# A change to a kernel

A Trainium2 kernel in raw Bass. Each change is traced through the code before it is run; then its result is given, and at the end why.

## The inputs

The reference program's inputs, by name, type and shape:

~~~text
L0_attn_x: float32 [8, 1024, 128]
L0_attn_q_w: float32 [128, 128]
L0_attn_k_w: float32 [128, 128]
L0_attn_v_w: float32 [128, 128]
L0_attn_out_w: float32 [128, 128]
L0_attn_out_b: float32 [128]
L0_ffn_w1_w: float32 [512, 128]
L0_ffn_w1_s: float32 [512]
L0_ffn_w2_w: float32 [512, 128]
L0_ffn_w2_s: float32 [512]
L0_ffn_h1_w: float32 [512, 512]
L0_ffn_h1_s: float32 [512]
L0_ffn_h2_w: float32 [512, 512]
L0_ffn_h2_s: float32 [512]
L0_ffn_w3_w: float32 [128, 512]
L0_ffn_w3_s: float32 [128]
L1_attn_qk: float32 [128, 128]
L1_attn_ov: float32 [128, 128]
L1_ffn_ln_gamma: float32 [128]
L1_ffn_ln_beta: float32 [128]
L1_ffn_mu: float32 [128, 16, 16]
L1_ffn_scale: float32 [1]
L1_ffn_w1: float32 [16, 128, 32]
L1_ffn_b1: float32 [16, 32]
L1_ffn_w2: float32 [16, 32, 128]
L1_ffn_b2: float32 [16, 128]
~~~

## The kernel

This version passes the check below. Parts that the changes do not touch are left out, as marked.

~~~python
from contextlib import ExitStack
import concourse.bass as bass
from concourse import mybir
F32 = mybir.dt.float32
F32R = mybir.dt.float32r
ALU = mybir.AluOpType
ACT = mybir.ActivationFunctionType
AX_X = mybir.AxisListType.X
P = 128
B = 8
S = 1024
D = 128
NT = S // P
TT = B * NT
CH = 512
HID = 512
MC = HID // P
H = 16
HD = D // H
G = 4
NG = H // G
KBLK = 64
NKB = S // KBLK
QT = CH // P
UNITS = 2 * NG
SCALE0 = float(HD) ** -0.5
LN_EPS = 1e-5
def wait(eng, sem, value):
    if not (isinstance(value, int) and value <= 0):
        eng.wait_ge(sem, value)
def make_identity(nc, ctx, ident, ident_done):
    block = ctx.enter_context(nc.Block())
    @block.gpsimd
    def _(pool):
        pool.memset(ident[:, :], 0.0).then_inc(ident_done, 1)
        pool.wait_ge(ident_done, 1)
        pool.affine_select(out=ident[:, :], in_=ident[:, :], compare_op=ALU.not_equal, fill=1.0, base=0,
                           pattern=[[-1, P]], channel_multiplier=1).then_inc(ident_done, 1)
def head_attention(nc, t, ident, X, scr, loads):
    with ExitStack() as ctx:
        def sb(name, shape, dt=F32):
            return ctx.enter_context(nc.sbuf_tensor(name, shape, dt))
        def sem(name):
            return ctx.enter_context(nc.semaphore(name))
        TILES = G * QT
        LEAD = TILES // 2
        NBLK = 1 + NKB // 2
        PIECES = 6
        ROWS = 34
        q_scr, k_scr, z_scr, o_scr, s_scr, d_scr, r_scr = (scr[n] for n in ("q", "k", "z", "o", "s", "d", "r"))
        w = [sb(f"w_{n}", [P, D]) for n in "qkv"]
        xt = X[:, 0:NT, :].rearrange("p t d -> p (t d)")
        raw = X[:, NT:3 * NT, :].rearrange("p (o t) d -> p o (t d)", o=2)
        v_in = X[:, 3 * NT:4 * NT, :]
        stage = [X[:, (4 + 2 * o) * NT:(6 + 2 * o) * NT, :].rearrange("p (a t) d -> p a (t d)", a=2) for o in range(2)]
        q_st = [sb(f"q_stack{g}", [P, 2, S], F32R) for g in range(NG)]
        k_st = [sb(f"k_stack{g}", [P, 2, S], F32R) for g in range(NG)]
        v_pad = [sb(f"v_pad{i}", [P, NT, G, 32]) for i in range(2)]
        prob = sb("prob", [P, 2, G, CH])
        blk_max = sb("blk_max", [P, 2, G, QT, NBLK])
        first_max, row_max = sb("first_max", [P, 2, G, QT]), sb("row_max", [P, 2, G, QT])
        max_parts = sb("max_parts", [P, QT, P])
        maxT = [sb(f"maxT{i}", [P, CH]) for i in range(2)]
        zeros, minus = sb("zeros", [P, NT, G, HD]), sb("minus", [P, NT * G * HD])
        oT = sb("oT", [P, CH])
        sums, corr = sb("sums", [P, P]), sb("corr", [P, P])
# ... lines 67 to 79 stand in the diff
        x_loaded, w_loaded = sem("x_loaded"), sem("w_loaded")
        projected, piece_copied = sem("projected"), sem("piece_copied")
        part_hi, part_lo = sem("part_hi"), sem("part_lo")
        q_stored, k_stored, z_stored = sem("q_stored"), sem("k_stored"), sem("z_stored")
        first_stored = [sem(f"first_stored{g}") for g in range(NG)]
        stack_loaded = [sem(f"stack_loaded{g}") for g in range(NG)]
        const_set, ones_loaded, pads_set, v_padded = sem("const_set_a"), sem("ones_loaded"), sem("pads_set"), sem("v_padded")
        max_scored, max_taken, first_done, max_done = sem("max_scored"), sem("max_taken"), sem("first_done"), sem("max_done")
        max_hi, max_split, max_turned, max_copied = sem("max_hi"), sem("max_split"), sem("max_turned"), sem("max_copied")
        max_placed, diff_kept = sem("max_placed"), [sem(f"diff_kept{i}") for i in range(2)]
        scored, exp_done, pv_done = sem("scored"), sem("exp_done"), sem("pv_done")
        acc_copied, o_kept, sums_kept = sem("acc_copied"), sem("o_kept"), sem("sums_kept")
        den_loaded, corr_done, den_done, den_stored = sem("den_loaded"), sem("corr_done"), sem("den_done"), sem("den_stored")
        summed = sem("summed")
        block = ctx.enter_context(nc.Block())
        def each_batch(eng, body):
            body(0, True, False)
            for b in range(1, B - 1):
                body(b, False, False)
            body(B - 1, False, True)
        def head_rows(h):
            return slice(64 * (h % 2), 64 * (h % 2) + ROWS)
        @block.sync
        def _(sp):
            def load_x(n):
                wait(sp, projected, n * PIECES)
                sp.dma_start(xt[:, :], t["xT"][:, bass.ds(n * S, S)]).then_inc(x_loaded, 16)
            def store_q(n):
                sp.wait_ge(part_lo, n * 2 + 1)
                sp.dma_start(q_scr[n].rearrange("p (r a) s -> p r (a s)", r=2),
                             stage[0][:, :, :].rearrange("p a s -> p (a s)").unsqueeze(1).to_broadcast([P, 2, 2 * S])
                             ).then_inc(q_stored, 16)
            def store_k(n):
                sp.wait_ge(part_lo, n * 2 + 2)
                for r in range(2):
                    sp.dma_start(k_scr[n].rearrange("p (a r) s -> p r a s", r=2)[:, r, :, :],
                                 stage[1][:, :, :]).then_inc(k_stored, 16)
            def store_first(o, g):
                sp.wait_ge(part_lo, o + 1)
                rows = slice(g * G * HD, (g + 1) * G * HD)
                for r in range(2):
                    dst = (q_scr[0, rows, 2 * r:2 * r + 2, :], k_scr[0, rows, :, :].rearrange("p (a r) s -> p r a s", r=2)[:, r, :, :])[o]
                    sp.dma_start(dst, stage[o][rows, :, :]).then_inc(first_stored[g], 16)
            def load_stacks(n, g):
                if n == 0:
                    sp.wait_ge(first_stored[g], 4 * 16)
                else:
                    sp.wait_ge(q_stored, n * 16)
                    sp.wait_ge(k_stored, n * 32)
                for tiles, src in ((q_st, q_scr), (k_st, k_scr)):
                    four = src[n, g * G * HD:(g + 1) * G * HD, :, :].rearrange("(p e d) j s -> e (d j) p s", p=2, e=2)
                    for e in range(2):
                        sp.dma_start(tiles[g][64 * e:64 * e + 32, :, :].bitcast(F32), four[e]).then_inc(stack_loaded[g], 16)
                for e in range(2):
                    sp.dma_start(q_st[g][64 * e + 32:64 * e + ROWS, :, :].bitcast(F32), z_scr[0]).then_inc(stack_loaded[g], 16)
            def place_max(b, unit, u):
                g, part = u % UNITS // 2, u % 2
                sp.wait_ge(max_copied, unit + 1)
                if u == UNITS:
                    for kept in diff_kept:
                        sp.wait_ge(kept, b * (UNITS * 8) + UNITS * 8)
                for e in range(2):
                    sp.dma_start(q_st[g][64 * e + 32:64 * e + ROWS, :, part * CH:(part + 1) * CH].bitcast(F32),
                                 maxT[u % 2][32 * e:32 * e + 4, :]).then_inc(max_placed, 16)
                sp.dma_start(d_scr[b + u // UNITS, g * G:(g + 1) * G, part * CH:(part + 1) * CH],
                             maxT[u % 2][64:64 + G, :]).then_inc(diff_kept[u % 2], 16)
            def keep_output(n, unit, v):
                g, part = v // 2, v % 2
                sp.wait_ge(acc_copied, unit + 1)
                sp.dma_start(s_scr.rearrange("b h s -> (b h) s")[bass.ds(n * H + g * G, G), part * CH:(part + 1) * CH], oT[HD:P:32, :]).then_inc(sums_kept, 16)
                for h in range(G):
                    sp.dma_start(o_scr[n, (g * G + h) * HD:(g * G + h + 1) * HD, part * CH:(part + 1) * CH],
                                 oT[32 * h:32 * h + HD, :]).then_inc(o_kept, 16)
            def load_denominators(n):
                sp.wait_ge(sums_kept, n * (UNITS * 16) + UNITS * 16)
                wait(sp, den_stored, n * 16)
                for tile, src in ((sums, s_scr), (corr, d_scr)):
                    sp.dma_start(tile[:, :], src.rearrange("b h (a c) -> (b h a) c", c=P)[bass.ds(n * P, P), :]).then_inc(den_loaded, 16)
            def store_denominators(n):
                sp.wait_ge(den_done, n + 1)
                sp.dma_start(r_scr.rearrange("b h (a c) -> (b h a) c", c=P)[bass.ds(n * P, P), :], sums[:, :]).then_inc(den_stored, 16)
            load_x(0)
            for tile, src in zip(w, (t["wqT"], t["wkT"], t["wvT"])):
                sp.dma_start(tile[:, :], src).then_inc(w_loaded, 16)
            sp.wait_ge(const_set, 2)
            for i, tile in enumerate((zeros[0:16, :, :, :].rearrange("p a b c -> p (a b c)"), minus[0:16, :])):
                sp.dma_start(z_scr[i].rearrange("r a (c s) -> (r a c) s", c=4), tile).then_inc(z_stored, 16)
            sp.wait_ge(z_stored, 32)
            for g in range(NG):
                for e in range(2):
                    sp.dma_start(k_st[g][64 * e + 32:64 * e + ROWS, :, :].bitcast(F32), z_scr[1]).then_inc(ones_loaded, 16)
            for o in range(2):
                store_first(o, 0)
            load_stacks(0, 0)
            for o in range(2):
                store_first(o, 1)
            load_stacks(0, 1)
# ... lines 177 to 182 stand in the diff
            def batch(b, first, last):
# ... lines 184 to 190 stand in the diff
                        load_stacks(b + (g + 2) // NG, (g + 2) % NG)
                    if u == 1 and not first:
                        load_denominators(b - 1)
                    if not (first and u == 0):
                        keep_output(b if u > 0 else b - 1, unit - 1, (u - 1) % UNITS)
                    if u == 3 and not first:
                        store_denominators(b - 1)
                    if not (last and u == UNITS - 1):
                        place_max(b, unit + 1, u + 1)
                    if u == 2 and not last:
                        store_q(b + 1)
                        store_k(b + 1)
            each_batch(sp, batch)
            keep_output(B - 1, B * UNITS - 1, UNITS - 1)
            for kept in diff_kept:
                sp.wait_ge(kept, B * UNITS * 8)
            load_denominators(B - 1)
            store_denominators(B - 1)
            sp.wait_ge(o_kept, B * UNITS * G * 16)
            sp.wait_ge(den_stored, B * 16)
            sp.wait_ge(loads[0][2], len(loads) * 16)
        @block.gpsimd
        def _(pool):
            pool.memset(zeros[:, :, :, :], 0.0).then_inc(const_set, 1)
            pool.memset(minus[:, :], -1.0).then_inc(const_set, 1)
            pool.memset(max_parts[:, :, :], 0.0).then_inc(const_set, 1)
            pool.memset(v_pad[0][:, :, :, :], 0.0).then_inc(const_set, 1)
            pool.memset(v_pad[1][:, :, :, :], 0.0).then_inc(const_set, 1)
            pool.wait_ge(const_set, 5)
            for i in range(2):
                pool.memset(v_pad[i][P - KBLK:P, NT - 1, :, HD:HD + 1], 1.0).then_inc(pads_set, 1)
            pool.wait_ge(pads_set, 2)
            def split_piece(n, o):
                pool.wait_ge(piece_copied, n * PIECES + (2 * o + 2))
                for g in range(NG if n == 1 else 0):
                    pool.wait_ge(first_stored[g], 4 * 16)
                wait(pool, (q_stored, k_stored)[o], (n - 1) * (16, 32)[o])
                pool.tensor_tensor(stage[o][:, 0, :].bitcast(F32R), raw[:, o, :], zeros[:, 0, 0, 0:1].to_broadcast([P, S]),
                                   ALU.add).then_inc(part_hi, 1)
                pool.wait_ge(part_hi, n * 2 + (o + 1))
                pool.tensor_tensor(stage[o][:, 1, :].bitcast(F32R), raw[:, o, :], stage[o][:, 0, :],
                                   ALU.subtract).then_inc(part_lo, 1)
            def pad_values(n, g, group):
                pool.wait_ge(piece_copied, n * PIECES + PIECES)
                wait(pool, pv_done, (group - 1) * (2 * NT))
                pool.tensor_tensor(v_pad[g % 2][:, :, :, 0:HD],
                                   v_in[:, :, g * G * HD:(g + 1) * G * HD].rearrange("p t (h d) -> p t h d", d=HD),
                                   zeros[:, :, :, :], ALU.add).then_inc(v_padded, 1)
            def split_max(unit, u):
                parts = max_parts[:, :, :].rearrange("p q (e r) -> p e q r", r=32)
                tops = row_max[:, u % 2, :, :].rearrange("p (a e) q -> p e q a", e=2)
                flat = zeros[:, 0, :, :].rearrange("p e (q a) -> p e q a", a=2)[:, 0:2, :, :]
                wait(pool, max_turned, unit)
                pool.wait_ge(max_done, unit + 1)
                pool.tensor_tensor(parts[:, 0:2, :, 0:2].bitcast(F32R), tops, flat, ALU.add).then_inc(max_hi, 1)
                pool.tensor_tensor(max_parts[:, :, 64:64 + G].rearrange("p q h -> p h q"), first_max[:, u % 2, :, :],
                                   row_max[:, u % 2, :, :], ALU.subtract).then_inc(max_split, 1)
                pool.wait_ge(max_hi, unit + 1)
                pool.tensor_tensor(parts[:, 0:2, :, 2:4], tops, parts[:, 0:2, :, 0:2], ALU.subtract).then_inc(max_split, 1)
            pad_values(0, 0, 0)
            split_max(0, 0)
            def batch(b, first, last):
                for u in range(UNITS):
                    unit = b * UNITS + u
                    if u % 2 == 0 and not (last and u == UNITS - 2):
                        g = u // 2 + 1
                        pad_values(b + g // NG, g % NG, b * NG + g)
                    if not (last and u == UNITS - 1):
                        split_max(unit + 1, u + 1)
                    if u in (1, 2) and not last:
                        split_piece(b + 1, u - 1)
            each_batch(pool, batch)
        @block.vector
        def _(dve):
            def max_tile(unit, u, s):
                pair, q, half = s // (2 * QT), s // 2 % QT, s % 2
                heads = slice(2 * pair, 2 * pair + 2)
                dve.wait_ge(max_scored, unit * TILES + (s + 1))
                if half == 0:
                    dve.tensor_reduce(blk_max[:, u % 2, heads, q, 0], max_ps[half][:, :].rearrange("p (e k) -> p e k", e=2),
                                      AX_X, ALU.max).then_inc(max_taken, 1)
                else:
                    dve.tensor_reduce(blk_max[:, u % 2, heads, q, 1:NBLK],
                                      max_ps[half][:, :].rearrange("p (e n k) -> p e n k", e=2, k=KBLK),
                                      AX_X, ALU.max).then_inc(max_taken, 1)
            def row_maxima(unit, u):
                wait(dve, max_split, unit * 2 - 2)
                dve.wait_ge(max_taken, unit * TILES + TILES)
                dve.tensor_reduce(first_max[:, u % 2, :, :], blk_max[:, u % 2, :, :, 0:NBLK - 1], AX_X, ALU.max).then_inc(first_done, 1)
                dve.wait_ge(first_done, unit + 1)
                dve.tensor_tensor(row_max[:, u % 2, :, :], first_max[:, u % 2, :, :], blk_max[:, u % 2, :, :, NBLK - 1],
                                  ALU.max).then_inc(max_done, 1)
            def copy_acc(unit):
                dve.wait_ge(pv_done, unit * NT + NT)
                wait(dve, o_kept, unit * (G * 16))
                wait(dve, sums_kept, unit * 16)
                dve.tensor_copy(oT[:, :], acc[:, :]).then_inc(acc_copied, 1)
            def denominators(n):
                dve.wait_ge(corr_done, n + 1)
                dve.scalar_tensor_tensor(sums[:, :], corr[:, :], 1.0, sums[:, :], ALU.add, ALU.mult).then_inc(summed, 1)
                dve.wait_ge(summed, n + 1)
                dve.reciprocal(sums[:, :], sums[:, :]).then_inc(den_done, 1)
            for o in range(2):
                dve.wait_ge(piece_copied, 2 * o + 2)
                dve.tensor_copy(stage[o][:, 0, :].bitcast(F32R), raw[:, o, :]).then_inc(part_hi, 1)
                dve.wait_ge(part_hi, o + 1)
                dve.tensor_tensor(stage[o][:, 1, :].bitcast(F32R), raw[:, o, :], stage[o][:, 0, :],
                                  ALU.subtract).then_inc(part_lo, 1)
            for s in range(TILES):
                max_tile(0, 0, s)
            row_maxima(0, 0)
            for s in range(LEAD):
                max_tile(1, 1, s)
            def batch(b, first, last):
                for u in range(UNITS):
                    unit = b * UNITS + u
                    for i in range(TILES):
                        ahead, s = 1 + (i + LEAD) // TILES, (i + LEAD) % TILES
                        if not (last and u + ahead >= UNITS):
                            max_tile(unit + ahead, u + ahead, s)
                            if s == TILES - 1:
                                row_maxima(unit + ahead, u + ahead)
                        if i == 1 and not (first and u == 0):
                            copy_acc(unit - 1)
                        if u == 2 and i == 4 and not first:
                            denominators(b - 1)
            each_batch(dve, batch)
            copy_acc(B * UNITS - 1)
            denominators(B - 1)
        @block.scalar
        def _(act):
            def copy_piece(n, j, src):
                act.wait_ge(projected, n * PIECES + (j + 1))
                c = j % 2
                if j < 4:
                    wait(act, part_lo, n * 2 - 2 + j // 2 + 1)
                    act.activation(raw[:, j // 2, c * CH:(c + 1) * CH], src, ACT.Copy).then_inc(piece_copied, 1)
                else:
                    wait(act, v_padded, n * NG)
                    act.activation(v_in[:, c * QT:(c + 1) * QT, :].rearrange("p a b -> p (a b)"), src,
                                   ACT.Copy).then_inc(piece_copied, 1)
            def copy_max(unit, u):
                act.wait_ge(max_turned, unit + 1)
                wait(act, diff_kept[u % 2], (unit - u % 2) * 8)
                act.activation(maxT[u % 2][:, :], ring[bank_of(("n", 0))][:, :], ACT.Copy).then_inc(max_copied, 1)
            def correct(n):
                act.wait_ge(den_loaded, n * 32 + 32)
                act.activation(corr[:, :], corr[:, :], ACT.Exp, scale=SCALE0).then_inc(corr_done, 1)
            for j in range(4):
                copy_piece(0, j, max_ps[j // 2][:, j % 2 * CH:(j % 2 + 1) * CH])
# ... lines 341 to 346 stand in the diff
                    for tile in range(NT):
                        tiles = b * (UNITS * NT) + (u * NT + tile)
                        wait(act, pv_done, tiles - 1)
                        for h in range(G):
                            act.wait_ge(scored, b * (UNITS * NT * G) + ((u * NT + tile) * G + h + 1))
                            act.activation(prob[:, tile % 2, h, :], ring[bank_of(("s", tile * G + h))][:, :], ACT.Exp,
                                           scale=SCALE0).then_inc(exp_done, 1)
                        if tile == 4 and not (last and u == UNITS - 1):
                            copy_max(unit + 1, u + 1)
                        if tile == 7 and u == 1 and not first:
# ... lines 357 to 364 stand in the diff
        def _(pe):
            def wait_bank(turn, b, u, last):
                unit = b * UNITS + u
                k, back = TURNS.index(turn), 0
                while True:
                    k -= len(ring)
                    if k < 0:
                        k, back = k + len(TURNS), back + 1
                    kind, n = TURNS[k]
# ... lines 374 to 380 stand in the diff
                    wait(pe, exp_done, (unit - back) * (NT * G) + (n + 1))
# ... lines 382 to 388 stand in the diff
                    pe.wait_ge(x_loaded, n * 16 + 16)
                if j < 4:
                    mm = pe.matmul(dst, w[j // 2][:, :], xt[:, c * CH:(c + 1) * CH], start=True, stop=True)
                else:
                    for i in range(QT):
                        mm = pe.matmul(dst[:, i * D:(i + 1) * D], xt[:, (c * QT + i) * P:(c * QT + i + 1) * P], w[2][:, :],
                                       start=True, stop=True)
                mm.then_inc(projected, 1)
            def max_pair(n, unit, u, s):
                g, part = u % UNITS // 2, u % 2
                pair, q, half = s // (2 * QT), s // 2 % QT, s % 2
                if s == 0 and part == 0:
                    pe.wait_ge(stack_loaded[g], n * 96 + 96)
                wait(pe, max_taken, unit * TILES + (s - 1))
                q0 = part * CH + q * P
                for e in range(2):
                    rows = head_rows(2 * pair + e)
                    mm = pe.matmul(max_ps[half][:, e * CH:(e + 1) * CH], q_st[g][rows, pair, q0:q0 + P],
                                   k_st[g][rows, pair, half * CH:(half + 1) * CH], start=True, stop=True)
                mm.then_inc(max_scored, 1)
            def score_tile(b, u, tile, h, last):
                g, part = u // 2, u % 2
                turn = ("s", tile * G + h)
                rows = head_rows(h)
                wait_bank(turn, b, u, last)
                pe.matmul(ring[bank_of(turn)][:, :], k_st[g][rows, h // 2, tile * P:(tile + 1) * P],
                          q_st[g][rows, h // 2, part * CH:(part + 1) * CH], start=True, stop=True).then_inc(scored, 1)
            def values(b, unit, u, tile, half):
                g = u % UNITS // 2
                cols = slice(half * (CH // 2), (half + 1) * (CH // 2))
                if tile == 0 and half == 0:
                    wait(pe, acc_copied, unit)
                    if u % 2 == 0:
                        pe.wait_ge(v_padded, b * NG + (g + 1))
                pe.wait_ge(exp_done, b * (UNITS * NT * G) + ((u * NT + tile) * G + G))
                for h in range(G):
                    mm = pe.matmul(acc[32 * h:32 * h + 32, cols], v_pad[g % 2][:, tile, h, :], prob[:, tile % 2, h, cols],
                                   start=(tile == 0 and half == 0), stop=(tile == NT - 1 and half == 1), skip_group_check=True)
                if half == 1:
                    mm.then_inc(pv_done, 1)
            def turn_max(unit):
                pe.wait_ge(max_split, unit * 2 + 2)
                bank = ring[bank_of(("n", 0))]
                for q in range(QT):
                    mm = pe.transpose(bank[:, q * P:(q + 1) * P], max_parts[:, q, :], ident[:, :])
                mm.then_inc(max_turned, 1)
            pe.wait_ge(w_loaded, 3 * 16)
            for j in range(4):
                project(0, j, max_ps[j // 2][:, j % 2 * CH:(j % 2 + 1) * CH])
            for j in range(4, PIECES):
                project(0, j, ring[j % 2][:, :])
            pe.wait_ge(piece_copied, PIECES)
            pe.wait_ge(ones_loaded, 8 * 16)
            for s in range(TILES):
                max_pair(0, 0, 0, s)
            for s in range(2):
                max_pair(0, 1, 1, s)
            pe.wait_ge(const_set, 5)
# ... lines 447 to 452 stand in the diff
                    pe.wait_ge(max_placed, (unit + 1) * 32)
                    for tile in range(NT):
                        def ahead_max(h):
                            i = 2 * tile + h
                            ahead, s = 1 + (i + LEAD) // TILES, (i + LEAD) % TILES
                            if not (last and u + ahead >= UNITS):
                                max_pair(b + (u + ahead) // UNITS, unit + ahead, u + ahead, s)
                        def values_before(half):
                            if tile > 0:
# ... lines 462 to 483 stand in the diff
def norm_apply(dve, src, stats, moments, rstd, dst, sems, count, tiles=QT):
    dve.wait_ge(sems["rstd"], count + 1)
    for j in range(tiles):
        op = dve.tensor_scalar(dst(j), src[:, j, :], moments[:, j, 0:1], rstd[:, j:j + 1], ALU.subtract, ALU.mult)
    return op
def norm_stats(dve, src, stats, moments, sems, count, tiles=QT):
    for j in range(tiles):
        dve.bn_stats(stats[:, j, :], src[:, j, :]).then_inc(sems["stats"], 1)
    dve.wait_ge(sems["stats"], count * tiles + tiles)
    dve.memset(moments[:, tiles, 0:1], 0.0)
    for j in range(tiles):
        dve.bn_aggr(moments[:, j, :], stats[:, j, :]).then_inc(sems["moments"], 1)
def norm_rstd(pool, moments, var_eps, rstd, eps, half, sems, count, tiles=QT):
    pool.wait_ge(sems["moments"], count * tiles + tiles)
    wait(pool, sems["used"], count)
    pool.tensor_tensor(var_eps[:, :], moments[:, 0:tiles, 1], eps[:, :], ALU.add).then_inc(sems["var"], 1)
    pool.wait_ge(sems["var"], count + 1)
    pool.tensor_tensor(rstd[:, :], var_eps[:, :], half[:, :], ALU.pow).then_inc(sems["rstd"], 1)
def gated_mlp(nc, ident, t, W, o_scr, r_scr, X):
    with ExitStack() as ctx:
        def sb(name, shape, dt=F32):
            return ctx.enter_context(nc.sbuf_tensor(name, shape, dt))
        def sem(name):
            return ctx.enter_context(nc.semaphore(name))
        wo, w1, w2, h1, h2, w3, s3, bias = (W[n] for n in ("wo", "w1", "w2", "h1", "h2", "w3", "s3", "bias"))
        scales = {n: W[n] for n in ("s1", "s2", "g1", "g2")}
        x_in = [sb(f"x_in{i}", [P, QT, D]) for i in range(2)]
        xb, pre = sb("xb", [P, QT, D]), sb("pre", [P, QT, D])
        inv, o_in = ([sb(f"{n}{i}", [P, CH]) for i in range(2)] for n in ("inv", "o_in"))
        x1 = [sb(f"x1_{i}", [P, QT, D]) for i in range(2)]
        oT, x1T = sb("oT_c", [P, CH]), sb("x1T", [P, CH])
        silu = sb("silu", [P, 2, CH])
        gated, hid1, hid2 = (sb(n, [P, MC, CH]) for n in ("gated", "hid1", "hid2"))
        post = sb("post", [P, QT, D])
        const = {n: sb(f"c_{n}", [P, QT]) for n in ("eps", "half")}
        ln = {k: dict(stats=sb(f"stats_{k}", [P, QT, 6]), moments=sb(f"moments_{k}", [P, QT + 1, 2]),
                      var=sb(f"var_{k}", [P, QT]), rstd=sb(f"rstd_{k}", [P, QT]),
                      sems={n: sem(f"{k}_{n}") for n in ("stats", "moments", "var", "rstd", "used")})
              for k in ("front", "back")}
        ring = [ctx.enter_context(nc.psum_tensor(f"ring{i}", [P, CH], F32)) for i in range(4)]
        turn, proj, down = (ctx.enter_context(nc.psum_tensor(n, [P, CH], F32)) for n in ("turn_c", "proj_c", "down_c"))
        const_set = sem("const_set")
        inv_loaded = [sem(f"inv_loaded{i}") for i in range(2)]
        x_loaded = [sem(f"x_in_loaded{i}") for i in range(2)]
        xb_done, oT_done, projected = (sem(n) for n in ("xb_done", "oT_done", "projected2"))
        pre_done, x1_done, x1_turned, x1T_done = (sem(n) for n in ("pre_done", "x1_done", "x1_turned", "x1T_done"))
        ab_done, silu_done, gated_done, hid_done, gelu_done = (sem(n) for n in ("ab_done", "silu_done", "gated_done", "hid_done", "gelu_done"))
        down_done, scaled, post_done, x2_done = (sem(n) for n in ("down_done", "scaled", "post_done", "x2_done"))
        block = ctx.enter_context(nc.Block())
        N = B * 2
        def each_pair(eng, body):
            body(0, True, False)
            for b in range(1, B - 1):
                body(b, False, False)
            body(B - 1, False, True)
        @block.sync
        def _(sp):
            def load_x(c, par):
                wait(sp, xb_done, c - 1)
                sp.dma_start(x_in[par][:, :, :],
                             t["x"].rearrange("b (t p) d -> p (b t) d", p=P)[:, bass.ds(c * QT, QT), :]
                             ).then_inc(x_loaded[par], 16)
            def load_inverse(c, b, par):
                wait(sp, oT_done, c - 1)
                sp.dma_start(inv[par][:, :], r_scr[b, :, par * CH:(par + 1) * CH].unsqueeze(1).to_broadcast([H, HD, CH])
                             ).then_inc(inv_loaded[par], 16)
                sp.dma_start(o_in[par][:, :], o_scr[b, :, par * CH:(par + 1) * CH]).then_inc(inv_loaded[par], 16)
            for i in range(2):
                load_inverse(i, 0, i)
                load_x(i, i)
            def pair(b, first, last):
                if not last:
                    for i in range(2):
                        load_inverse(b * 2 + (2 + i), b + 1, i)
                        load_x(b * 2 + (2 + i), i)
            each_pair(sp, pair)
        @block.gpsimd
        def _(pool):
            pool.memset(const["eps"][:, :], LN_EPS).then_inc(const_set, 1)
            pool.memset(const["half"][:, :], -0.5).then_inc(const_set, 1)
# ... lines 564 to 574 left out
            def pair(b, first, last):
                for i in range(2):
# ... lines 577 to 579 left out
                    if not (first and i == 0):
                        rstd("back", c - 1)
# ... lines 582 to 584 left out
            rstd("back", N - 1)
        @block.vector
        def _(dve):
# ... lines 588 to 605 left out
            def gate(c):
                for m in range(MC):
# ... lines 608 to 611 left out
                    dve.scalar_tensor_tensor(gated[:, m, :], ring[(2 * m + 1) % 4][:, :], scales["s2"][:, m:m + 1],
                                             silu[:, m % 2, :], ALU.mult, ALU.mult).then_inc(gated_done, 1)
            def back(c, par):
# ... lines 615 to 621 left out
                s = ln["back"]
# ... lines 623 to 631 left out
            def pair(b, first, last):
                for i in range(2):
                    c = b * 2 + i
                    gate(c)
                    if not (first and i == 0):
                        back(c - 1, 1 - i)
# ... lines 638 to 642 left out
            back(N - 1, 1)
        @block.scalar
        def _(act):
# ... lines 646 to 649 left out
            def gelu(c, n, dst, scale, m):
                act.wait_ge(hid_done, c * (2 * MC) + (n + 1))
                act.activation(dst[:, m, :], ring[n % 4][:, :], ACT.Gelu, scale=scale[:, m:m + 1]).then_inc(gelu_done, 1)
            copy_x1T(0)
            def pair(b, first, last):
                for i in range(2):
                    c = b * 2 + i
                    for m in range(MC):
                        act.wait_ge(ab_done, c * (2 * MC) + (2 * m + 1))
                        wait(act, gated_done, c * MC + (m - 1))
                        act.activation(silu[:, m % 2, :], ring[2 * m % 4][:, :], ACT.Silu,
# ... lines 661 to 673 left out
        def _(pe):
            def project(c):
                pe.wait_ge(oT_done, c + 1)
                wait(pe, pre_done, c)
                for j in range(QT):
                    mm = pe.matmul(proj[:, j * D:(j + 1) * D], oT[:, j * P:(j + 1) * P], wo[:, :], start=True, stop=True)
                mm.then_inc(projected, 1)
# ... lines 681 to 686 left out
            def gates(c, tiles):
                pe.wait_ge(x1T_done, c + 1)
                for m in tiles:
                    for o, w in enumerate((w1, w2)):
# ... lines 691 to 696 left out
                        pe.matmul(ring[(2 * m + o) % 4][:, :], w[:, m * P:(m + 1) * P], x1T[:, :], start=True,
                                  stop=True).then_inc(ab_done, 1)
            def hidden(c, n, w, src, m):
# ... lines 700 to 705 left out
                for k in range(MC):
# ... lines 707 to 710 left out
                    mm = pe.matmul(ring[n % 4][:, :], w[:, k, m * P:(m + 1) * P], src[:, k, :], start=(k == 0),
# ... lines 712 to 721 left out
            project(0)
            turn_x1(0, 0)
            gates(0, (0, 1))
            def pair(b, first, last):
                for i in range(2):
# ... lines 727 to 729 left out
                    for m in range(MC):
                        if m == 2 and ahead:
                            project(c + 1)
# ... lines 733 to 741 left out
def causal_attention(nc, ident, W, X):
    with ExitStack() as ctx:
        def sb(name, shape, dt=F32):
            return ctx.enter_context(nc.sbuf_tensor(name, shape, dt))
        def sem(name):
            return ctx.enter_context(nc.semaphore(name))
        def ps(name, cols=CH):
            return ctx.enter_context(nc.psum_tensor(name, [P, cols], F32))
        SC = float(D) ** -0.5
        PIECES = 6
        TURNS = sum((i // QT) + 1 for i in range(NT))
# ... lines 753 to 768 left out
        xs_done, made, copied = sem("xs_done"), sem("piece_made"), sem("piece_copied")
# ... lines 770 to 824 left out
        def _(dve):
# ... lines 826 to 835 left out
            def copy_piece(bb, f, par):
                dve.wait_ge(made, bb * PIECES + (f + 1))
                if f == 0:
                    wait(dve, scored, bb * NT - NT)
                if f == 4:
                    wait(dve, pv_done, bb * NT - NT)
                h = f % 2
                dst = (xT[par][:, h * CH:(h + 1) * CH], yT[par][:, h * CH:(h + 1) * CH],
                       xov[par][:, h * QT:(h + 1) * QT, :].rearrange("p a b -> p (a b)"))[f // 2]
                dve.tensor_copy(dst, piece[:, :]).then_inc(copied, 1)
# ... lines 846 to 865 left out
            for f in range(PIECES):
                copy_piece(0, f, 0)
            dve.wait_ge(mask_set, 1)
            softmax_top(0, 0)
            def batch(bb, par, first, last):
                for i in range(NT):
                    if not (last and i == NT - 1):
                        softmax_top(bb + (i + 1) // NT, (i + 1) % NT)
                    if 1 <= i <= PIECES and not last:
                        copy_piece(bb + 1, i - 1, 1 - par)
# ... lines 876 to 890 left out
        def _(pe):
            def make_piece(bb, f, par):
                if f == 0:
                    pe.wait_ge(xs_done, bb + 1)
                wait(pe, copied, bb * PIECES + f)
# ... lines 896 to 907 left out
            def scores(bb, i, par):
                if i == 0:
                    pe.wait_ge(copied, bb * PIECES + 4)
# ... lines 911 to 925 left out
            def values(bb, i, par):
                pe.wait_ge(turn_copied, bb * TURNS + turns_to(i))
                wait(pe, pre_done, bb * NT + i)
                if i == 0:
                    pe.wait_ge(copied, bb * PIECES + PIECES)
# ... lines 931 to 933 left out
            for f in range(PIECES):
                make_piece(0, f, 0)
            scores(0, 0, 0)
            def batch(bb, par, first, last):
                for i in range(NT):
# ... lines 939 to 942 left out
                    if 1 <= i <= PIECES and not last:
# ... lines 944 to 954 left out
def soft_experts(nc, ident, W, X, out):
    with ExitStack() as ctx:
        def sb(name, shape, dt=F32):
            return ctx.enter_context(nc.sbuf_tensor(name, shape, dt))
        def sem(name):
            return ctx.enter_context(nc.semaphore(name))
        def ps(name, cols=CH):
            return ctx.enter_context(nc.psum_tensor(name, [P, cols], F32))
# ... lines 963 to 988 left out
        ring, colp = [ps(f"ring_e{i}") for i in range(2)], ps("colp", 2 * CH)
# ... lines 990 to 1007 left out
        def task(name, b):
            tasks, before = (FRONT, 0) if b is None else (BACK if isinstance(b, int) and b == B - 1 else BOTH, None)
            k = tasks.index(name)
            if before is None:
# ... lines 1012 to 1077 left out
        def _(dve):
# ... lines 1079 to 1107 left out
            def row_max(b, s, q):
                i = ring_wait(dve, f"rl{q}", s)
                wait(dve, row_negged, b * 4 + q)
                dve.tensor_reduce(row_top[:, 2 * q:2 * q + 2], ring[i][:, :].rearrange("p (t s) -> p t s", s=SL), AX_X,
# ... lines 1112 to 1216 left out
        def _(act):
# ... lines 1218 to 1221 left out
            def row_exps(b, par, s, q):
                i, _ = task(f"rl{q}", s)
                act.wait_ge(row_negged, b * 4 + (q + 1))
                if q == 0:
                    i3, before = task("cT3", None if s is None or (isinstance(s, int) and s == 0) else s - 1)
                    if s is not None:
                        act.wait_ge(ring_ready[i3], before + 1)
                    wait(act, row_inved, b - 1)
                for j in range(2):
                    tile = 2 * q + j
                    op = act.activation(comb[:, tile, :], ring[i][:, j * SL:(j + 1) * SL], ACT.Exp,
# ... lines 1233 to 1236 left out
            def copy_x(s):
                for q in range(2):
                    i = ring_wait(f"xT{q}", s)
                    if q == 0 and s is not None:
                        act.wait_ge(col_scored, s * 2 + 2)
                    act.activation(xuT[:, q * CH:(q + 1) * CH], ring[i][:, :], ACT.Copy).then_inc(ring_free[i], 1)
# ... lines 1243 to 1246 left out
            def turn_copies(names, dst, s):
                for q in names:
                    i = ring_wait(q, s)
                    act.activation(dst(int(q[2])), ring[i][:, :], ACT.Copy).then_inc(ring_free[i], 1)
# ... lines 1251 to 1286 left out
        def _(pe):
            def fill(name, s, ops):
                i, before = task(name, s)
                wait(pe, ring_free[i], before)
                ops(ring[i]).then_inc(ring_ready[i], 1)
# ... lines 1292 to 1396 left out
def weight_tiles(nc, ctx, t, loaded):
# ... lines 1398 to 1400 left out
    def tile(name, shape, src, part=None):
        if name not in W:
            W[name] = ctx.enter_context(nc.sbuf_tensor(f"w_{name}", shape, F32))
        dst = W[name][tuple(slice(None) for _ in shape)] if part is None else W[name][:, part, :]
# ... lines 1405 to 1425 left out
def build(nc, t, out):
    def dram(name, shape, dt):
        return nc.dram_tensor(name, shape, dt, kind="Internal").ap()
# ... lines 1429 to 1431 left out
    with ExitStack() as top:
        def sb(ctx, name, shape, dt=F32):
            return ctx.enter_context(nc.sbuf_tensor(name, shape, dt))
# ... lines 1435 to 1444 left out
def kernel(**inputs):
# ... lines 1446 to 1469 left out
    for name, a in arrays.items():
        fed[f"in_{name}"] = a
        given[name] = nc.dram_tensor(f"in_{name}", a.shape, mybir.dt.from_np(a.dtype), kind="ExternalInput").ap()
    out = nc.dram_tensor("out", (B, S, D), F32, kind="ExternalOutput").ap()
    build(nc, given, out)
    return run_bass_kernel_spmd(nc, [fed], core_ids=[0]).results[0]["out"]
~~~

## The check

Each version is built for the chip and then run in the instruction-level simulator with its race detector on. The run must end, and the outputs must be finite and agree with the reference within bounds. A version can fail by a data race, a semaphore race, a deadlock, NaN or inf, wrong values, a read of memory that it has not written, or a refusal by the build. The simulator fills memory that was never written with NaN and refuses most reads of bytes that still belong to an earlier tile. The race detector takes semaphore waits and drains, with what follows from them, as order. Queue order serves between TensorE's matmuls and transposes, except in the row-tile case below; on another engine it does not order a compute instruction's write after an earlier compute instruction's read, whatever the distance. It also counts as data races, when nothing orders them, two engines on one PSUM bank and 32-partition quadrant, reads included; two matmuls from different row tiles of one tiling mode into one bank and quadrant; and two Pool instructions in which different Q7 cores both read or both write the same 16 partitions, the cores being counted from each operand's start partition. A wait on an engine's compute instruction covers its earlier compute instructions. Most reads of SBUF or PSUM bytes last written under another tensor's name are refused, padding included.

## Change 1, to the kernel above

~~~diff
--- before.py
+++ after.py
@@ -67,13 +67,16 @@
         psum = [ctx.enter_context(nc.psum_tensor(f"bank{i}", [P, CH], F32)) for i in range(4)]
         max_ps = [ctx.enter_context(nc.psum_tensor(f"max_ps{i}", [P, 2 * CH], F32)) for i in range(2)]
         ring, acc = psum[0:3], psum[3]
+        early = [acc] + [psum[i] for i in range(3)]
         TURNS = []
         for tile in range(NT):
             TURNS += [("s", tile * G + h) for h in range(G)]
             TURNS += {1: [("p", 0)], 3: [("p", 1)], 4: [("n", 0)], 6: [("p", 2)]}.get(tile, [])
         assert len(TURNS) % len(ring) == 0
         PIECE_TILES = (1, 3, 6)
-        def piece_of(u, i):
+        def piece_of(b, u, i):
+            if b == 0 and u < 5:
+                return None
             return {1: (0, 1, 2), 2: (None, 3, None), 5: (4, 5, None)}.get(u, (None,) * 3)[i]
         def bank_of(turn):
             return TURNS.index(turn) % len(ring)
@@ -177,6 +180,7 @@
             for g in (2, 3):
                 for o in range(2):
                     store_first(o, g)
+            load_x(1)
             place_max(0, 0, 0)
             for dst, src, done in loads:
                 sp.dma_start(dst, src).then_inc(done, 16)
@@ -184,7 +188,7 @@
                 for u in range(UNITS):
                     unit = b * UNITS + u
                     g = u // 2
-                    if u == 0 and not last:
+                    if u == 0 and not first and not last:
                         load_x(b + 1)
                     if u % 2 == 0 and not (last and g >= 2):
                         wait(sp, pv_done, b * (UNITS * NT) + (u - 2) * NT)
@@ -341,6 +345,8 @@
             for j in range(4, PIECES):
                 copy_piece(0, j, ring[j % 2][:, :])
             copy_max(0, 0)
+            for j in range(4):
+                copy_piece(1, j, early[j][:, :])
             def batch(b, first, last):
                 for u in range(UNITS):
                     unit = b * UNITS + u
@@ -357,8 +363,8 @@
                             correct(b - 1)
                         if tile in PIECE_TILES and not last:
                             i = PIECE_TILES.index(tile)
-                            if piece_of(u, i) is not None:
-                                copy_piece(b + 1, piece_of(u, i), ring[bank_of(("p", i))][:, :])
+                            if piece_of(b, u, i) is not None:
+                                copy_piece(b + 1, piece_of(b, u, i), ring[bank_of(("p", i))][:, :])
             each_batch(act, batch)
             correct(B - 1)
         @block.tensor
@@ -374,7 +380,7 @@
                     v = (u - back) % UNITS
                     if kind == "n" and last and u - back == UNITS - 1:
                         continue
-                    if kind == "p" and (piece_of(v, n) is None or (last and u >= back)):
+                    if kind == "p" and (piece_of(b if u >= back else b - 1, v, n) is None or (last and u >= back)):
                         continue
                     break
                 if kind == "s":
@@ -382,7 +388,7 @@
                 elif kind == "n":
                     wait(pe, max_copied, unit - back + 2)
                 else:
-                    pe.wait_ge(piece_copied, (b + (1 if u >= back else 0)) * PIECES + (piece_of(v, n) + 1))
+                    pe.wait_ge(piece_copied, (b + (1 if u >= back else 0)) * PIECES + (piece_of(b if u >= back else b - 1, v, n) + 1))
             def project(n, j, dst):
                 c = j % 2
                 if j == 0:
@@ -447,6 +453,11 @@
             turn_max(0)
             for s in range(2, LEAD):
                 max_pair(0, 1, 1, s)
+                if s % 2 == 1 and s >= 3 and (s - 3) // 2 < 2:
+                    project(1, (s - 3) // 2, early[(s - 3) // 2][:, :])
+            for j in range(2, 4):
+                project(1, j, early[j][:, :])
+            pe.wait_ge(piece_copied, PIECES + 4)
             def batch(b, first, last):
                 for u in range(UNITS):
                     unit = b * UNITS + u
@@ -462,22 +473,22 @@
                                 values(b, unit, u, tile - 1, half)
                             elif not (first and u == 0):
                                 values(b, unit - 1, u - 1, NT - 1, half)
+                        ahead_max(0)
                         score_tile(b, u, tile, 0, last)
                         score_tile(b, u, tile, 1, last)
-                        ahead_max(0)
+                        ahead_max(1)
                         values_before(0)
                         score_tile(b, u, tile, 2, last)
                         score_tile(b, u, tile, 3, last)
-                        ahead_max(1)
                         values_before(1)
                         if tile == 4 and not (last and u == UNITS - 1):
                             wait_bank(("n", 0), b, u, last)
                             turn_max(unit + 1)
                         if tile in PIECE_TILES and not last:
                             i = PIECE_TILES.index(tile)
-                            if piece_of(u, i) is not None:
+                            if piece_of(b, u, i) is not None:
                                 wait_bank(("p", i), b, u, last)
-                                project(b + 1, piece_of(u, i), ring[bank_of(("p", i))][:, :])
+                                project(b + 1, piece_of(b, u, i), ring[bank_of(("p", i))][:, :])
             each_batch(pe, batch)
             for half in range(2):
                 values(B - 1, B * UNITS - 1, UNITS - 1, NT - 1, half)
~~~

### Trace

1. The hunks, in order.
- `early = [acc] + [psum[i] for i in range(3)]` is new: early[0] is bank3 (acc), and early[1], early[2], early[3] are ring[0], ring[1], ring[2]. `piece_of` gains `b` and returns None for b == 0 with u < 5.
- SP: `load_x(1)` goes ahead of `place_max(0, 0, 0)`, and the load at u == 0 is skipped for the first batch. Touches xt, x_loaded, projected.
- ACT: `copy_piece(1, j, early[j][:, :])` for j 0..3 follows `copy_max(0, 0)`; the in-batch call takes the new `piece_of`.
- PE `wait_bank`: the skip test and the piece_copied count take the batch of the turn looked at.
- PE prologue: project(1, 0) after s=3, project(1, 1) after s=5, then project(1, 2) and project(1, 3), then a wait for piece_copied 10.
- PE loop: `ahead_max(0)` moves before score tiles 0 and 1, and `ahead_max(1)` before `values_before(0)`.

2. Is xt safe from the early load? `load_x(1)` waits for projected >= 1*6, so all six batch-0 projections have finished reading xt. `project(1, 0)` waits for x_loaded 32. `load_x(2)` runs at b=1, u=0 and waits for projected 12; pieces 4 and 5 of batch 1 come at b=0, u=5 and are the 11th and 12th increments. The last load is load_x(7) at b=6. No batch is loaded twice and none is missed.

3. Can that load hang? On SP it stands behind store_first and load_stacks for groups 0 and 1, and store_first for groups 2 and 3. Those need part_lo 1 and 2 and first_stored, and DVE produces both part_lo values before its first max_tile. PE has passed six projections by then. The load gets through, and x_loaded reaches 32.

4. The copies into raw: copy_piece(1, 0) and (1, 1) wait for part_lo 1, and (1, 2) and (1, 3) for part_lo 2. DVE's subtract that increments part_lo is its last read of that raw half, and its earlier copy is covered. Could Pool's split_piece(1, 0) now increment part_hi or part_lo while DVE is still on o=1? It waits for piece_copied 8, and it also waits for first_stored[g] 64 on all four groups. That needs the o=1 stores, which follow part_lo 2. The increments stay ordered.

5. Which turn holds which bank? TURNS has tile 0 at 0..3; tile 1 at 4..7 with p0 at 8; tile 2 at 9..12; tile 3 at 13..16 with p1 at 17; tile 4 at 18..21 with n0 at 22. Thus `bank_of(("n", 0))` = 22 % 3 = 1. Tile 5 is 23..26, tile 6 is 27..30, and p2 at 31 is also bank 1. p0 and p1 use bank 2. The total is 36 turns, divisible by 3.

6. Early destinations one at a time. project(1, 0) writes acc; nothing used bank3 before it. project(1, 1) writes ring[0], which held piece 4 of batch 0; PE has waited for `piece_copied, PIECES`, so ACT's read is covered. project(1, 3) writes ring[2], not used before. project(1, 2) writes early[2] = psum[1] = ring[1].

7. ring[1] has a second user in the prologue. `turn_max(0)` takes `bank = ring[bank_of(("n", 0))]`, bank 1, and transposes four blocks into it. ACT's `copy_max(0, 0)` waits for max_turned 1 and reads the whole of ring[1] into maxT[0], then increments max_copied. Does PE wait for max_copied, or anything after it, before project(1, 2)?
- `project` waits on x_loaded only, and only at j == 0.
- max_pair(0, 1, 1, s) for s 2..7 waits for max_taken 16+1 up to 16+6. It has part 1, so no stack wait.
- The `piece_copied` wait for 10 stands after all four projections.
- The `max_placed` wait, (0+1)*32, stands inside the batch loop, later still.

8. Could one of those waits carry the ACT copy indirectly? max_taken is DVE's. Up to there DVE has waited for piece_copied 2 and 4, part_hi, max_scored, first_done and its own max_taken; none follows copy_max. x_loaded 32 comes from SP's load_x(1), which SP issues before place_max(0, 0, 0), the first SP instruction to wait on max_copied. The SP waits before it are on projected, const_set, z_stored, part_lo and first_stored. Pool's max_split 2 precedes turn_max itself. No path runs from max_copied 1 to project(1, 2).

9. So the ACT read of ring[1] and the PE write of all 512 columns of ring[1] are unordered. All 128 partitions meet, so each quadrant of the bank is shared. The Trainium skill's PSUM page says TensorE writing and ScalarE reading one bank and quadrant at once is a collision, and asks for a semaphore guard by bank. The six max_pair calls in between only spend time. In the old code the first reuse of ring[1] came after the max_placed wait, whose DMAs follow max_copied 1; the new projections stand ahead of it.

10. Remaining prologue: ACT reads early[j] after projected 7 + j. The wait for piece_copied 10 covers all four reads and copy_max(0, 0) before score_tile or values touch ring or acc. It protects what follows, but not project(1, 2).

11. Loop order: at tile 0, the ahead tiles are s=8 and s=9, wanting 7 and 8 tiles taken. DVE reaches copy_acc(unit-1) only after taking s=9, so PE gets to the previous unit's last values. At tile 1, s=11 wants ten taken, through s=9, also before copy_acc. At tile 4, s=0 still precedes s=1. No cycle appears here.

12. `wait_bank`: for b=1 looking back, v is 7 or another late u of batch 0; back is at most 1. At b=0, u=5, p0 gives piece 4 and a count of 6+5 = 11, which agrees with four early copies plus one. For b=0, u=0 looking back, `piece_of(-1, 7, n)` is None and the loop moves on. The counts agree.

13. Weighing: the counts, the xt reuse and the loop order close. The one open place is bank 1 between `copy_max(0, 0)` and `project(1, 2, early[2])`, and it is unordered on every schedule. A late ACT would also place wrong maxima, but the missing order should be met first. The forecast is a data race on that PSUM bank.

Verdict before the run: it fails with a data race (chance of passing: 4 in 100).

### Result

The version failed with a data race.

~~~text
PsumBankConflict: PSUM bank conflict (core 0): PE WRITE(bank1) and the earlier Activation READ(bank1) both use PSUM bank 1, partitions 0-31, and nothing orders them: the earlier instruction is Activation instruction #7 and engine PE is only synchronized with Activation instructions through #6.
Prior Instruction I-4411 : ACT Activation wait:S[max_turned]>=1 out=[dt.float32@maxT0_set:[[512, 128], [1, 512]]] in=[dt.float32@bank1_set:[[512, 128], [1, 512]], 0, 1, 0] func=ActivationFunctionType.Copy  update:S[max_copied]++1
Current Instruction I-9446 :  PE Matmult out=[dt.float32@bank1_set:[[512, 128], [1, 512]]] in=[dt.float32@X_set:[[8192, 128], [1, 512]], dt.float32@w_k_set:[[128, 128], [1, 128]]] start_tensor_calc=True stop_tensor_calc=True tile_size=(128, 128) tile_position=(0, 0)  update:S[projected]++1
~~~

## Trying a fix

Steps 7 to 9 found this: Activation's instruction #7 is `copy_max(0, 0)` reading bank1, and PE, synchronized through #6 only, is at `project(1, 2)`. PE must wait for `max_copied` 1; placed after `project(1, 1)`, the wait leaves both earlier projections ahead.

~~~diff
--- before.py
+++ after.py
@@ -456,4 +456,5 @@
                 if s % 2 == 1 and s >= 3 and (s - 3) // 2 < 2:
                     project(1, (s - 3) // 2, early[(s - 3) // 2][:, :])
+            pe.wait_ge(max_copied, 1)
             for j in range(2, 4):
                 project(1, j, early[j][:, :])
~~~

The increment of `max_copied` comes with the end of the bank 1 read, so the wait orders `project(1, 2)` after it. No cycle arises: `copy_max(0, 0)` needs `turn_max(0)`, already issued, and ACT reaches it before any early copy. Later `max_copied` increments follow in ACT order. The remaining risk is a fault in the reordered loop that the first one hid; the counts recounted there agree. Chance of passing: 91 in 100.

The patched version passed the check.

The run confirms that the wait for `max_copied` 1 cures the fault and that no second one shows in the check; the patched version was not run on a chip. It gives up a possible overlap: `project(1, 3)` writes `ring[2]`, which needs no such wait, yet stands behind it in PE's queue. The wait could also stand earlier, after `turn_max(0)`, but would then hold `max_pair` calls too.

## Why change 1 failed

The deciding rule is the check's: two engines on one PSUM bank and quadrant need an order, reads included. In the earlier kernel the `max_placed` wait stood before the first write to `ring[1]` after `turn_max(0)`.

A chip could meet this fault too. The Trainium skill's PSUM page says that such an overlap raises `PSUM_COLLISION` and mostly gives the reader wrong data, and a late ACT would copy projections as maxima. How often the two would overlap in time was not run.

The trace in hindsight. The forecast was right. Step 7 decided it by asking who had finished with `ring[1]`, and step 8 closed the indirect paths from `max_copied` to `project(1, 2)`. Recounted: the `max_taken` waits of 17 to 22 for s = 2 to 7, the turn indices 8, 17, 22 and 31, and the `piece_copied` values 8, 10 and 11 all agree with the code. Step 12 is false in one detail that leaves the forecast alone: looking back past turn 0 lands only on turns 33 to 35, all score turns of tile 7, so `wait_bank` never reaches a "p" turn of an earlier unit, `piece_of(-1, 7, n)` is never called, and for b=1 the only earlier-batch u seen is 7. The patched version keeps the early `load_x(1)`, the new loop order and the `piece_of(b, ...)` counts, so the simulator accepts the places that steps 2 to 4, 11 and 12 closed. The trace named no second fault, and the run showed none.

To carry over. When work is moved into a prologue and borrows PSUM banks, list for each bank and quadrant its last use by another engine, read or write, and find the PE wait that covers that use, directly or through other waits, before the first new write; a wait placed after the borrowed write protects only later uses.
